# A change to a kernel

A Trainium2 kernel in Tile for eight cores. Each change is traced through the code before it is run; then its result is given, and at the end why.

## The inputs

From the reference program:

~~~python
kernel_name = 'mk_vit_tower_d1_tok_img768_r4_dad0ba'
~~~

The reference program's inputs, by name, type and shape, before any split over the cores:

~~~text
x: bfloat16 [16, 128, 192, 1]
L0_tok_dw_w: bfloat16 [192, 1, 7, 1]
L0_tok_pw_w: bfloat16 [192, 192]
L0_tok_pw_b: bfloat16 [192]
L0_tok_ln_g: bfloat16 [192]
L0_tok_ln_b: bfloat16 [192]
L0_attn_W_attn: bfloat16 [192, 576]
L0_attn_b_attn: bfloat16 [576]
L0_attn_W_proj: bfloat16 [192, 192]
L0_attn_b_proj: bfloat16 [192]
L0_ffn_Wr: bfloat16 [192, 8]
L0_ffn_w1: bfloat16 [8, 192, 768]
L0_ffn_w3: bfloat16 [8, 192, 768]
L0_ffn_w2: bfloat16 [8, 768, 192]
L0_ffn_s1: bfloat16 [192, 768]
L0_ffn_s3: bfloat16 [192, 768]
L0_ffn_s2: bfloat16 [768, 192]
~~~

## The kernel

This version passes the check below. Lines that stand in the diff are not repeated here, as marked.

~~~python
import numpy as np
import ml_dtypes
# ... lines 3 to 8 stand in the diff
ACTF = mybir.ActivationFunctionType
AX = mybir.AxisListType
NE = 8
INNER = 768
D = 192
# ... lines 14 to 391 stand in the diff
~~~

## The check

Each version is built for the chip and then run in the instruction-level simulator with its race detector on. The run must end, and the outputs must be finite and agree with the reference within bounds. A version can fail by a data race, a semaphore race, a deadlock, NaN or inf, wrong values, a read of memory that it has not written, or a refusal by the build. The simulator fills memory that was never written with NaN and refuses most reads of bytes that still belong to an earlier tile. Tile gives a tile its slot at its first write; tiles of one tag take their slots in the order in which the code first writes them, while other ready work may be reordered; a deadlock over slots is found when the kernel is built.

## Change 1, to the kernel above

~~~diff
--- before.py
+++ after.py
@@ -3,6 +3,7 @@
 import concourse.bass as bass
 import concourse.tile as tile
 from concourse import mybir
+from contextlib import ExitStack
 F32 = mybir.dt.float32
 BF = mybir.dt.bfloat16
 ALU = mybir.AluOpType
@@ -14,378 +15,429 @@
 P = 128
 CAP = 640
 NEG = -1.0e30
+SL = 120
 def input_shard_spec():
     return {"x": (("core_a", "core_b", "hbm"), None, None, None)}
 def _consts():
-    ident = np.eye(P)
     tri = (np.arange(P)[:, None] < np.arange(P)[None, :]).astype(np.float64)
     ones = np.ones((P, P))
     mask = np.where(np.arange(P)[None, :] <= np.arange(P)[:, None], 0.0, NEG)
-    iota = np.tile(np.arange(P)[None, :].astype(np.float64), (P, 1))
-    cb = np.concatenate([ident, tri, ones, iota, mask, mask, mask], axis=1)
-    return cb.astype(ml_dtypes.bfloat16)
+    iota = np.tile(np.repeat(np.arange(SL), NE)[None, :].astype(np.float64), (P, 1))
+    c1 = np.concatenate([mask, mask, mask, tri, ones], axis=1)
+    return c1.astype(ml_dtypes.bfloat16), iota.astype(ml_dtypes.bfloat16)
 def kernel(tc: tile.TileContext, ins: dict, outs: list) -> None:
     nc = tc.nc
     V, S, T, G = nc.vector, nc.scalar, nc.tensor, nc.gpsimd
     out = outs[0]
     ins = {k: v[tuple(slice(None) for _ in v.shape)] for k, v in ins.items()}
     x = ins["x"]
-    cb_d = nc.inline_tensor(_consts(), name="cbf")
+    c1_np, iota_np = _consts()
+    cb_d = nc.inline_tensor(c1_np, name="cbf")
+    io_d = nc.inline_tensor(iota_np, name="ciota")
+    idb_d = nc.inline_tensor(np.eye(P).astype(ml_dtypes.bfloat16), name="cidb")
     idf_d = nc.inline_tensor(np.eye(P, dtype=np.float32), name="cidf")
-    from contextlib import ExitStack
     with ExitStack() as st:
         cp = st.enter_context(tc.sbuf_pool(name="const", bufs=1))
         wp = st.enter_context(tc.sbuf_pool(name="wts", bufs=1))
         ap_ = st.enter_context(tc.sbuf_pool(name="acts", bufs=1))
-        wk = st.enter_context(tc.sbuf_pool(name="work", bufs=3))
+        wk = st.enter_context(tc.sbuf_pool(name="work", bufs=4))
         ps = st.enter_context(tc.psum_pool(name="ps", bufs=1))
-        def psA(shape, dt=F32, name="pa"):
-            return ps.tile(shape, dt, tag="A", bufs=3, name=name)
-        def psB(shape, dt=F32, name="pb"):
-            return ps.tile(shape, dt, tag="B", bufs=3, name=name)
+        def psS(shape, dt=F32, name="pS"):
+            return ps.tile(shape, dt, tag="S", bufs=4, name=name)
+        def psT(shape, dt=F32, name="pT"):
+            return ps.tile(shape, dt, tag="T", bufs=2, name=name)
+        def psO(shape, dt=F32, name="pO"):
+            return ps.tile(shape, dt, tag="O", bufs=2, name=name)
         x_sb = cp.tile([P, 2, D], BF, name="x_sb")
         nc.sync.dma_start(out=x_sb[:], in_=x[:, :, :, 0].rearrange("b l d -> l b d"))
-        cb = cp.tile([P, 7 * P], BF, name="cb")
+        identt = cp.tile([P, P], BF, name="ident")
+        nc.scalar.dma_start(out=identt[:], in_=idb_d[:, :])
+        ident = identt[:]
+        dw_sb = cp.tile([96, 2, 7], BF, name="dw_sb")
+        nc.sync.dma_start(out=dw_sb[:], in_=ins["L0_tok_dw_w"].rearrange("(c p) a k b -> p c (a k b)", p=96))
+        pw_sb = cp.tile([96, 2, D], BF, name="pw_sb")
+        nc.scalar.dma_start(out=pw_sb[:], in_=ins["L0_tok_pw_w"].rearrange("(c p) d -> p c d", p=96))
+        pwT = cp.tile([97, 2, D], BF, name="pwT")
+        nc.sync.dma_start(out=pwT[96:97, 1, :], in_=ins["L0_tok_pw_b"].unsqueeze(0))
+        gb = cp.tile([P, 2, D], BF, name="gb")
+        nc.scalar.dma_start(out=gb[:, 0, :], in_=ins["L0_tok_ln_g"].partition_broadcast(P))
+        nc.sync.dma_start(out=gb[:, 1, :], in_=ins["L0_tok_ln_b"].partition_broadcast(P))
+        wa = cp.tile([97, 2, 3 * D], BF, name="wa")
+        nc.scalar.dma_start(out=wa[0:96], in_=ins["L0_attn_W_attn"].rearrange("(c p) n -> p c n", p=96))
+        nc.sync.dma_start(out=wa[96:97, 1, :], in_=ins["L0_attn_b_attn"].unsqueeze(0))
+        cb = cp.tile([P, 5 * P], BF, name="cb")
         nc.scalar.dma_start(out=cb[:], in_=cb_d[:, :])
-        ident = cb[:, 0:P]
-        tri = cb[:, P:2 * P]
-        ones = cb[:, 2 * P:3 * P]
-        iota = cb[:, 3 * P:4 * P]
-        mask3 = cb[:, 4 * P:7 * P]
-        pw_sb = cp.tile([96, 2, D], BF, name="pw_sb")
-        nc.sync.dma_start(out=pw_sb[:], in_=ins["L0_tok_pw_w"].rearrange("(c p) d -> p c d", p=96))
-        dw_sb = cp.tile([96, 2, 7], BF, name="dw_sb")
-        nc.scalar.dma_start(out=dw_sb[:], in_=ins["L0_tok_dw_w"].rearrange("(c p) a k b -> p c (a k b)", p=96))
-        rows = cp.tile([1, 3 * D + 3 * D], BF, name="rows")
-        nc.scalar.dma_start(out=rows[:, 0:D], in_=ins["L0_tok_pw_b"].unsqueeze(0))
-        nc.scalar.dma_start(out=rows[:, D:2 * D], in_=ins["L0_attn_b_proj"].unsqueeze(0))
-        nc.scalar.dma_start(out=rows[:, 3 * D:6 * D], in_=ins["L0_attn_b_attn"].unsqueeze(0))
-        gb = cp.tile([P, 2, D], BF, name="gb")
-        nc.sync.dma_start(out=gb[:, 0, :], in_=ins["L0_tok_ln_g"].partition_broadcast(P))
-        nc.sync.dma_start(out=gb[:, 1, :], in_=ins["L0_tok_ln_b"].partition_broadcast(P))
-        wa = cp.tile([96, 2, 3 * D], BF, name="wa")
-        nc.sync.dma_start(out=wa[:], in_=ins["L0_attn_W_attn"].rearrange("(c p) n -> p c n", p=96))
-        wpj = cp.tile([96, 2, D], BF, name="wpj")
-        nc.sync.dma_start(out=wpj[:], in_=ins["L0_attn_W_proj"].rearrange("(c p) n -> p c n", p=96))
-        wr = cp.tile([96, 2, NE], BF, name="wr")
-        nc.sync.dma_start(out=wr[:], in_=ins["L0_ffn_Wr"].rearrange("(c p) n -> p c n", p=96))
+        mask3 = cb[:, 0:3 * P]
+        tri = cb[:, 3 * P:4 * P]
+        ones = cb[:, 4 * P:5 * P]
+        wpj = cp.tile([97, 2, D], BF, name="wpj")
+        nc.sync.dma_start(out=wpj[0:96], in_=ins["L0_attn_W_proj"].rearrange("(c p) n -> p c n", p=96))
+        nc.sync.dma_start(out=wpj[96:97, 1, :], in_=ins["L0_attn_b_proj"].unsqueeze(0))
+        wr = cp.tile([P, 2, NE], BF, name="wr")
+        nc.sync.dma_start(out=wr[:, 0, :], in_=ins["L0_ffn_Wr"][0:P, :])
+        nc.sync.dma_start(out=wr[0:64, 1, :], in_=ins["L0_ffn_Wr"][P:D, :])
         idf = cp.tile([P, P], F32, name="idf")
-        nc.scalar.dma_start(out=idf[:], in_=idf_d[:, :])
-        s1 = wp.tile([96, 2, INNER], BF, name="s1")
-        s3 = wp.tile([96, 2, INNER], BF, name="s3")
+        nc.sync.dma_start(out=idf[:], in_=idf_d[:, :])
+        iota = cp.tile([P, SL, NE], BF, name="iota")
+        nc.sync.dma_start(out=iota[:].rearrange("p a b -> p (a b)"), in_=io_d[:, :])
+        sA = wp.tile([P, 2, INNER], BF, name="sA")
+        sB = wp.tile([P, INNER], BF, name="sB")
         s2 = wp.tile([P, 6, D], BF, name="s2")
-        nc.sync.dma_start(out=s1[:], in_=ins["L0_ffn_s1"].rearrange("(c p) n -> p c n", p=96))
-        nc.sync.dma_start(out=s3[:], in_=ins["L0_ffn_s3"].rearrange("(c p) n -> p c n", p=96))
+        nc.sync.dma_start(out=sA[:, 0, :], in_=ins["L0_ffn_s1"][0:P, :])
+        nc.sync.dma_start(out=sA[:, 1, :], in_=ins["L0_ffn_s3"][0:P, :])
+        nc.sync.dma_start(out=sB[0:64, :], in_=ins["L0_ffn_s1"][P:D, :])
+        nc.sync.dma_start(out=sB[64:128, :], in_=ins["L0_ffn_s3"][P:D, :])
         nc.sync.dma_start(out=s2[:], in_=ins["L0_ffn_s2"].rearrange("(c p) n -> p c n", p=P))
-        w1, w3, w2 = [], [], []
-        for e in range(NE):
-            a = wp.tile([96, 2, INNER], BF, name=f"w1_{e}")
-            b = wp.tile([96, 2, INNER], BF, name=f"w3_{e}")
-            c = wp.tile([P, 6, D], BF, name=f"w2_{e}")
-            nc.sync.dma_start(out=a[:], in_=ins["L0_ffn_w1"][e].rearrange("(c p) n -> p c n", p=96))
-            nc.sync.dma_start(out=b[:], in_=ins["L0_ffn_w3"][e].rearrange("(c p) n -> p c n", p=96))
-            nc.sync.dma_start(out=c[:], in_=ins["L0_ffn_w2"][e].rearrange("(c p) n -> p c n", p=P))
-            w1.append(a); w3.append(b); w2.append(c)
-        eps1 = cp.tile([P, 1], F32, name="nhalf")
-        G.memset(eps1[:], -0.5)
-        nhalf = eps1
-        def rstd_of(mv, eps, name):
-            r = wk.tile([P, 1], F32, name=name)
-            G.tensor_scalar(r[:], mv[:, 1:2], float(eps), None, op0=ALU.add)
-            G.tensor_tensor(r[:], r[:], nhalf[:], op=ALU.pow)
-            return r
-        diag = cp.tile([96, 14, 96], BF, name="diag")
-        dwf = cp.tile([96, 14], F32, name="dwf")
-        V.tensor_copy(dwf[:], dw_sb[:].rearrange("p c k -> p (c k)"))
-        for i in range(14):
-            (V if i % 2 == 0 else G).tensor_scalar(diag[:, i, :], ident[0:96, 0:96], dwf[:, i:i + 1], None, op0=ALU.mult)
+        wts = {}
+        for e0, e1 in ((0, 2), (2, 4), (4, 8)):
+            n = e1 - e0
+            a1 = wp.tile([P, n, INNER], BF, name=f"a1_{e0}")
+            a3 = wp.tile([P, n, INNER], BF, name=f"a3_{e0}")
+            b = wp.tile([P, n, INNER], BF, name=f"b_{e0}")
+            c = wp.tile([P, n, 6, D], BF, name=f"w2_{e0}")
+            nc.sync.dma_start(out=a1[:], in_=ins["L0_ffn_w1"][e0:e1, 0:P, :].rearrange("e p n -> p e n"))
+            nc.sync.dma_start(out=a3[:], in_=ins["L0_ffn_w3"][e0:e1, 0:P, :].rearrange("e p n -> p e n"))
+            nc.sync.dma_start(out=b[0:64], in_=ins["L0_ffn_w1"][e0:e1, P:D, :].rearrange("e p n -> p e n"))
+            nc.sync.dma_start(out=b[64:128], in_=ins["L0_ffn_w3"][e0:e1, P:D, :].rearrange("e p n -> p e n"))
+            for i in range(n):
+                nc.sync.dma_start(out=c[:, i], in_=ins["L0_ffn_w2"][e0 + i].rearrange("(c p) n -> p c n", p=P))
+                wts[e0 + i] = (a1[:, i, :], a3[:, i, :], b[:, i, :], c[:, i])
+        nhalf = cp.tile([P, 1], F32, name="nhalf")
+        G.memset(nhalf[:], -0.5)
         xT = cp.tile([96, 2, 2, 134], BF, name="xT")
         G.memset(xT[:, :, :, 0:3], 0.0)
         G.memset(xT[:, :, :, 131:134], 0.0)
-        pxT = psA([96, 2, 2, P], BF, name="pxT")
-        for s in range(2):
-            for c in range(2):
-                T.transpose(pxT[:, c, s, :], x_sb[:, s, c * 96:(c + 1) * 96], ident)
+        chi = [ap_.tile([97, 2, P], BF, name=f"chi{s}") for s in range(2)]
+        aT = [ap_.tile([97, 2, P], BF, name=f"aT{s}") for s in range(2)]
+        oT = [ap_.tile([97, 2, P], BF, name=f"oT{s}") for s in range(2)]
+        v_sb = [ap_.tile([P, 12, 17], BF, name=f"v{s}") for s in range(2)]
+        wap = ap_.tile([97, 2, 24, 32], BF, name="wap")
+        for s in range(2):
+            G.memset(chi[s][96:97, 1, :], 1.0)
+        G.memset(wap[:], 0.0)
+        for s in range(2):
+            G.memset(aT[s][96:97, 1, :], 1.0)
+            G.memset(oT[s][96:97, 1, :], 1.0)
+            G.memset(v_sb[s][:, :, 16:17], 1.0)
+        w3p = ap_.tile([P, 2, 2, 64], BF, name="w3p")
+        oh3 = ap_.tile([P, 2, 2, 64], BF, name="oh3")
+        G.memset(w3p[:], 0.0)
+        G.memset(oh3[:], 0.0)
+        def rstd_of(mv, eps, name):
+            r = wk.tile([P, 1], F32, name=name)
+            G.scalar_tensor_tensor(r[:], mv[:, 1:2], float(eps), nhalf[:], op0=ALU.add, op1=ALU.pow)
+            return r
+        def stats(src, name):
+            st6 = wk.tile([P, 6], F32, name="st6" + name)
+            mv = wk.tile([P, 2], F32, name="mv" + name)
+            V.bn_stats(st6[:], src)
+            V.bn_aggr(mv[:], st6[:])
+            return mv
+        diag = cp.tile([96, 14, 96], BF, name="diag")
+        dwv = dw_sb[:].rearrange("p c k -> p (c k)")
+        pxT = []
+        for s in range(2):
+            p_ = psT([96, 2, P], BF, name="pxT")
+            for c in range(2):
+                T.transpose(p_[:, c, :], x_sb[:, s, c * 96:(c + 1) * 96], ident)
+            (S.copy if s == 0 else V.tensor_copy)(xT[:, :, s, 3:131], p_[:])
         for c in range(2):
-            S.copy(xT[:, c, :, 3:131], pxT[:, c, :, :])
-        ppw = psA([96, 2, D], BF, name="ppw")
+            V.tensor_tensor(diag[:, 7 * c:7 * c + 7, :], ident[0:96, 0:96].unsqueeze(1).to_broadcast([96, 7, 96]),
+                            dwv[:, 7 * c:7 * c + 7].unsqueeze(2).to_broadcast([96, 7, 96]), op=ALU.mult)
+        ppw = psT([96, 2, D], BF, name="ppw")
         for c in range(2):
             for ec in range(2):
                 T.transpose(ppw[:, c, ec * 96:(ec + 1) * 96], pw_sb[:, ec, c * 96:(c + 1) * 96], ident[0:96, 0:96])
-        pwT = cp.tile([96, 2, D], BF, name="pwT")
-        V.tensor_copy(pwT[:], ppw[:])
-        chi = cp.tile([96, 2, 2 * P], BF, name="chi")
-        clo = cp.tile([96, 2, 2 * P], BF, name="clo")
+        S.copy(pwT[0:96], ppw[:])
+        clo = []
+        for s in range(2):
+            pc = psS([96, 2, P], name="pc")
+            for c in range(2):
+                for k in range(7):
+                    T.matmul(pc[:, c, :], lhsT=diag[:, c * 7 + k, :], rhs=xT[:, c, s, k:k + P], start=(k == 0), stop=(k == 6))
+            S.copy(chi[s][0:96], pc[:])
+            l = ap_.tile([96, 2, P], BF, name=f"clo{s}")
+            V.tensor_tensor(l[:], pc[:], chi[s][0:96], op=ALU.subtract)
+            clo.append(l)
+        py = []
+        for s in range(2):
+            p_ = psS([P, D], name="py")
+            for c in range(2):
+                kk = 96 + c
+                T.matmul(p_[:], lhsT=chi[s][0:kk, c, :], rhs=pwT[0:kk, c, :], start=(c == 0), stop=False)
+            for c in range(2):
+                T.matmul(p_[:], lhsT=clo[s][:, c, :], rhs=pwT[0:96, c, :], start=False, stop=(c == 1))
+            py.append(p_)
         for c in range(2):
-            pc = psB([96, 2, P], name="pc")
-            for k in range(7):
-                T.matmul(pc[:], lhsT=diag[:, c * 7 + k, :], rhs=xT[:, c, :, k:k + P], start=(k == 0), stop=(k == 6))
-            pcf = pc[:].rearrange("p s t -> p (s t)")
-            S.copy(chi[:, c, :], pcf)
-            V.tensor_tensor(clo[:, c, :], pcf, chi[:, c, :], op=ALU.subtract)
+            kk = 96 + c
+            G.tensor_copy(wap[0:kk, c, :, 0:16], wa[0:kk, c, 0:384].rearrange("p (h i) -> p h i", i=16))
         h = []
-        aT = ap_.tile([96, 2, 2 * P], BF, name="aT")
-        for s in range(2):
-            sl = slice(s * P, (s + 1) * P)
-            py = psA([P, D], name="py")
-            T.matmul(py[:], lhsT=ones[0:1, :], rhs=rows[:, 0:D], start=True, stop=False)
-            for c in range(2):
-                T.matmul(py[:], lhsT=chi[:, c, sl], rhs=pwT[:, c, :], start=False, stop=False)
-                T.matmul(py[:], lhsT=clo[:, c, sl], rhs=pwT[:, c, :], start=False, stop=(c == 1))
-            st6 = wk.tile([P, 6], F32, name="st6")
-            mv = wk.tile([P, 2], F32, name="mv")
-            V.bn_stats(st6[:], py[:])
-            V.bn_aggr(mv[:], st6[:])
+        for s in range(2):
+            mv = stats(py[s][:], "a")
             rs = rstd_of(mv, 1e-6, "rs1")
             t1 = wk.tile([P, D], F32, name="t1")
-            V.scalar_tensor_tensor(t1[:], py[:], mv[:, 0:1], gb[:, 0, :], op0=ALU.subtract, op1=ALU.mult)
+            V.scalar_tensor_tensor(t1[:], py[s][:], mv[:, 0:1], gb[:, 0, :], op0=ALU.subtract, op1=ALU.mult)
             t2 = wk.tile([P, D], F32, name="t2")
             V.scalar_tensor_tensor(t2[:], t1[:], rs[:], gb[:, 1, :], op0=ALU.mult, op1=ALU.add)
             hh = ap_.tile([P, D], F32, name=f"h{s}")
-            V.tensor_scalar(hh[:], t2[:], 0.0, None, op0=ALU.max)
+            S.activation(hh[:], t2[:], ACTF.Relu)
             h.append(hh)
-            st6 = wk.tile([P, 6], F32, name="st6b")
-            mv = wk.tile([P, 2], F32, name="mvb")
-            V.bn_stats(st6[:], hh[:])
-            V.bn_aggr(mv[:], st6[:])
+        for s in range(2):
+            mv = stats(h[s][:], "b")
             rs = rstd_of(mv, 1e-5, "rs2")
             a_sb = wk.tile([P, D], BF, name="a_sb")
-            V.tensor_scalar(a_sb[:], hh[:], mv[:, 0:1], rs[:], op0=ALU.subtract, op1=ALU.mult)
-            pa = psA([96, 2, P], BF, name="paT")
+            V.tensor_scalar(a_sb[:], h[s][:], mv[:, 0:1], rs[:], op0=ALU.subtract, op1=ALU.mult)
+            pa = psT([96, 2, P], BF, name="paT")
             for c in range(2):
                 T.transpose(pa[:, c, :], a_sb[:, c * 96:(c + 1) * 96], ident)
-            S.copy(aT[:, :, sl], pa[:])
-        qk = ap_.tile([P, 6, 2 * P], BF, name="qk")
-        wap = ap_.tile([96, 2, 24, 32], BF, name="wap")
-        G.memset(wap[:], 0.0)
-        for c in range(2):
-            G.tensor_copy(wap[:, c, :, 0:16], wa[:, c, 0:384].rearrange("p (h i) -> p h i", i=16))
-        bap = ap_.tile([1, 24, 32], BF, name="bap")
-        G.memset(bap[:], 0.0)
-        G.tensor_copy(bap[:, :, 0:16], rows[:, 3 * D:3 * D + 384].rearrange("p (h i) -> p h i", i=16))
-        for g in range(6):
-            pq = psB([P, 2 * P], name="pq")
-            T.matmul(pq[:], lhsT=bap[:, 4 * g:4 * g + 4, :].rearrange('p h i -> p (h i)'), rhs=ones2(cb), start=True, stop=False)
-            for c in range(2):
-                T.matmul(pq[:], lhsT=wap[:, c, 4 * g:4 * g + 4, :].rearrange('p h i -> p (h i)'), rhs=aT[:, c, :], start=False, stop=(c == 1))
-            if g % 2 == 0:
-                S.copy(qk[:, g, :], pq[:])
-            else:
-                V.tensor_copy(qk[:, g, :], pq[:])
-        v_sb = ap_.tile([P, 2, D], BF, name="v_sb")
+            S.copy(aT[s][0:96], pa[:])
+        wapf = wap[:].rearrange("p c h i -> p c (h i)")
+        qs, ks = [], []
+        for s in range(2):
+            tl = []
+            for w in range(2):
+                pq = psS([P, 3, P], name="pq")
+                for g in range(3):
+                    for c in range(2):
+                        kk = 96 + c
+                        o = (3 * w + g) * P
+                        T.matmul(pq[:, g, :], lhsT=wapf[0:kk, c, o:o + P], rhs=aT[s][0:kk, c, :], start=(c == 0), stop=(c == 1))
+                t_ = ap_.tile([P, 3, P], BF, name=f"qk{s}{w}")
+                if w == 0:
+                    S.activation(t_[:], pq[:], ACTF.Copy, scale=0.25)
+                else:
+                    V.tensor_copy(t_[:], pq[:])
+                tl.append(t_)
+            qs.append(tl[0])
+            ks.append(tl[1])
+            pv = psT([P, D], name="pv")
+            for c in range(2):
+                kk = 96 + c
+                T.matmul(pv[:], lhsT=aT[s][0:kk, c, :], rhs=wa[0:kk, c, 384:576], start=(c == 0), stop=(c == 1))
+            S.copy(v_sb[s][:, :, 0:16], pv[:].rearrange("p (h i) -> p h i", i=16))
+        fT = ap_.tile([P, 2, 2 * P], BF, name="fT")
+        fTlo = ap_.tile([P, 2, 2 * P], BF, name="fTlo")
+        f_hi = ap_.tile([P, 2, 2 * P], BF, name="f_hi")
+        h2h = ap_.tile([P, 2, D], BF, name="h2h")
+        h2l = ap_.tile([P, 2, D], BF, name="h2l")
         for s in range(2):
             sl = slice(s * P, (s + 1) * P)
-            pv = psA([P, D], name="pv")
-            T.matmul(pv[:], lhsT=ones[0:1, :], rhs=rows[:, 3 * D + 384:3 * D + 576], start=True, stop=False)
-            for c in range(2):
-                T.matmul(pv[:], lhsT=aT[:, c, sl], rhs=wa[:, c, 384:576], start=False, stop=(c == 1))
-            S.copy(v_sb[:, s, :], pv[:])
-        f32s, fhi = [], []
-        fT = ap_.tile([96, 2, 2 * P], BF, name="fT")
-        fTlo = ap_.tile([96, 2, 2 * P], BF, name="fTlo")
-        f_hi = ap_.tile([P, 2, D], BF, name="f_hi")
-        h2 = []
-        for s in range(2):
-            sl = slice(s * P, (s + 1) * P)
-            rsum = wk.tile([P, 12], F32, name="rsum")
-            po = ps.tile([P, 12, 16], F32, tag="O", bufs=2, name="po")
+            po = psO([P, 12, 17], name="po")
             for j in range(4):
-                sc = psB([P, 3, P], name="sc")
+                sc = psS([P, 3, P], name="sc")
                 T.matmul(sc[:], lhsT=ident, rhs=mask3.rearrange("p (a b) -> p a b", a=3), start=True, stop=False)
                 for g in range(3):
-                    T.matmul(sc[:, g, :], lhsT=qk[32 * j:32 * j + 16, g, sl], rhs=qk[32 * j:32 * j + 16, 3 + g, sl],
+                    T.matmul(sc[:, g, :], lhsT=qs[s][32 * j:32 * j + 16, g, :], rhs=ks[s][32 * j:32 * j + 16, g, :],
                              start=False, stop=(g == 2))
                 nm = wk.tile([P, 3], F32, name="nm")
-                V.tensor_reduce(nm[:], sc[:], axis=AX.X, op=ALU.max)
-                nm2 = wk.tile([P, 3], F32, name="nm2")
-                V.tensor_scalar(nm2[:], nm[:], -0.25, None, op0=ALU.mult)
+                V.tensor_reduce(nm[:], sc[:], axis=AX.X, op=ALU.max, negate=True)
                 pr = wk.tile([P, 3, P], BF, name="pr")
                 for g in range(3):
-                    S.activation(pr[:, g, :], sc[:, g, :], ACTF.Exp, bias=nm2[:, g:g + 1], scale=0.25,
-                                 accum_out=rsum[:, 4 * g + j:4 * g + j + 1])
-                pt = psA([P, 3, P], BF, name="pt")
+                    S.activation(pr[:, g, :], sc[:, g, :], ACTF.Exp, bias=nm[:, g:g + 1], scale=1.0)
+                pt = psT([P, 3, P], BF, name="pt")
                 for g in range(3):
                     T.transpose(pt[:, g, :], pr[:, g, :], ident)
                 prT = wk.tile([P, 3, P], BF, name="prT")
                 V.tensor_copy(prT[:], pt[:])
                 for g in range(3):
                     hd = 4 * g + j
-                    T.matmul(po[:, hd, :], lhsT=prT[:, g, :], rhs=v_sb[:, s, hd * 16:(hd + 1) * 16], start=True, stop=True)
+                    T.matmul(po[:, hd, :], lhsT=prT[:, g, :], rhs=v_sb[s][:, hd, :], start=True, stop=True)
             rr = wk.tile([P, 12], F32, name="rr")
-            V.reciprocal(rr[:], rsum[:])
+            V.reciprocal(rr[:], po[:, :, 16])
             o_sb = wk.tile([P, 12, 16], BF, name="o_sb")
-            V.tensor_tensor(o_sb[:], po[:], rr[:].unsqueeze(2).to_broadcast([P, 12, 16]), op=ALU.mult)
-            poT = psA([96, 2, P], BF, name="poT")
+            V.tensor_tensor(o_sb[:], po[:, :, 0:16], rr[:].unsqueeze(2).to_broadcast([P, 12, 16]), op=ALU.mult)
+            poT = psT([96, 2, P], BF, name="poT")
             of = o_sb[:].rearrange("p a b -> p (a b)")
             for c in range(2):
                 T.transpose(poT[:, c, :], of[:, c * 96:(c + 1) * 96], ident)
-            oT = wk.tile([96, 2, P], BF, name="oT")
-            S.copy(oT[:], poT[:])
-            pj = psA([P, D], name="pj")
-            T.matmul(pj[:], lhsT=ones[0:1, :], rhs=rows[:, D:2 * D], start=True, stop=False)
-            for c in range(2):
-                T.matmul(pj[:], lhsT=oT[:, c, :], rhs=wpj[:, c, :], start=False, stop=(c == 1))
+            S.copy(oT[s][0:96], poT[:])
+            pj = psT([P, D], name="pj")
+            for c in range(2):
+                kk = 96 + c
+                T.matmul(pj[:], lhsT=oT[s][0:kk, c, :], rhs=wpj[0:kk, c, :], start=(c == 0), stop=(c == 1))
             hh = ap_.tile([P, D], F32, name=f"h2_{s}")
             V.tensor_tensor(hh[:], h[s][:], pj[:], op=ALU.add)
-            h2.append(hh)
-            st6 = wk.tile([P, 6], F32, name="st6c")
-            mv = wk.tile([P, 2], F32, name="mvc")
-            V.bn_stats(st6[:], hh[:])
-            V.bn_aggr(mv[:], st6[:])
+            mv = stats(hh[:], "c")
             rs = rstd_of(mv, 1e-5, "rs3")
-            ff = wk.tile([P, D], F32, name="ff")
-            V.tensor_scalar(ff[:], hh[:], mv[:, 0:1], rs[:], op0=ALU.subtract, op1=ALU.mult)
-            G.tensor_copy(f_hi[:, s, :], ff[:])
-            pf = psA([96, 2, P], F32, name="pf")
-            for c in range(2):
-                T.transpose(pf[:, c, :], ff[:, c * 96:(c + 1) * 96], idf[:])
+            ff = wk.tile([P, 2 * P], F32, name="ff")
+            V.tensor_scalar(ff[:, 0:D], hh[:], mv[:, 0:1], rs[:], op0=ALU.subtract, op1=ALU.mult)
+            V.tensor_copy(ff[:, D:2 * P], ff[:, P:D])
+            pf = psT([P, 2, P], F32, name="pf")
+            for c in range(2):
+                T.transpose(pf[:, c, :], ff[:, c * P:(c + 1) * P], idf[:])
             S.copy(fT[:, :, sl], pf[:])
             V.tensor_tensor(fTlo[:, :, sl], pf[:], fT[:, :, sl], op=ALU.subtract)
+            G.tensor_copy(f_hi[:, s, :], ff[:])
+            G.tensor_copy(h2h[:, s, :], hh[:])
+            G.tensor_tensor(h2l[:, s, :], hh[:], h2h[:, s, :], op=ALU.subtract)
+        pl = psT([P, 2, NE], name="pl")
+        for s in range(2):
+            sl = slice(s * P, (s + 1) * P)
+            T.matmul(pl[:, s, :], lhsT=fT[:, 0, sl], rhs=wr[:, 0, :], start=True, stop=False)
+            T.matmul(pl[:, s, :], lhsT=fT[0:64, 1, sl], rhs=wr[0:64, 1, :], start=False, stop=False)
+            T.matmul(pl[:, s, :], lhsT=fTlo[:, 0, sl], rhs=wr[:, 0, :], start=False, stop=False)
+            T.matmul(pl[:, s, :], lhsT=fTlo[0:64, 1, sl], rhs=wr[0:64, 1, :], start=False, stop=True)
+        lg = ap_.tile([P, 2, NE], F32, name="lg")
+        V.tensor_copy(lg[:], pl[:])
+        m8 = ap_.tile([P, 2, 8], F32, name="m8")
+        for s in range(2):
+            V.max(m8[:, s, :], lg[:, s, :])
+        mk = ap_.tile([P, 2, NE], BF, name="mk")
+        V.tensor_tensor(mk[:], lg[:], m8[:, :, 1:2].to_broadcast([P, 2, NE]), op=ALU.is_ge)
+        pp = psT([P, 2, NE], name="pp")
+        T.matmul(pp[:], lhsT=tri, rhs=mk[:], start=True, stop=False)
+        T.matmul(pp[:, 1, :], lhsT=ones, rhs=mk[:, 0, :], start=False, stop=True)
+        off = ap_.tile([P, 2, NE], F32, name="off")
+        V.tensor_scalar(off[:], mk[:], -1000.0, 1000.0, op0=ALU.mult, op1=ALU.add)
+        posm = ap_.tile([P, 2, NE], BF, name="posm")
+        V.tensor_tensor(posm[:], pp[:], off[:], op=ALU.add)
+        Dh = ap_.tile([P, 2, SL, NE], BF, name="Dh")
+        HS = SL // 2
+        for hf in range(2):
+            for s in range(2):
+                V.tensor_tensor(Dh[:, s, hf * HS:(hf + 1) * HS, :], iota[:, hf * HS:(hf + 1) * HS, :],
+                                posm[:, s, :].unsqueeze(1).to_broadcast([P, HS, NE]), op=ALU.is_equal)
+        lgm = wk.tile([P, 2, NE], F32, name="lgm")
+        V.tensor_tensor(lgm[:], lg[:], m8[:, :, 0:1].to_broadcast([P, 2, NE]), op=ALU.subtract)
+        pe = wk.tile([P, 2, NE], F32, name="pe_")
+        S.activation(pe[:], lgm[:], ACTF.Exp)
+        def gate_up(w1a, w3a, wb, ra, rb, dst, n):
+            for c0 in range(0, 6, 3 if 3 * n <= 512 else 2):
+                per = 3 if 3 * n <= 512 else 2
+                pg = psS([P, per, n], name="pg")
+                pu = psS([P, per, n], name="pu")
+                for i in range(per):
+                    o = slice((c0 + i) * P, (c0 + i + 1) * P)
+                    T.matmul(pg[:, i, :], lhsT=w1a[:, o], rhs=ra, start=True, stop=False)
+                    T.matmul(pu[:, i, :], lhsT=w3a[:, o], rhs=ra, start=True, stop=False)
+                    T.matmul(pg[:, i, :], lhsT=wb[0:64, o], rhs=rb[0:64], start=False, stop=True)
+                    T.matmul(pu[:, i, :], lhsT=wb[64:128, o], rhs=rb[64:128], start=False, stop=True)
+                sg = wk.tile([P, per, n], BF, name="sg")
+                S.activation(sg[:], pg[:], ACTF.Silu)
+                V.tensor_tensor(dst[:, c0:c0 + per, :], sg[:], pu[:], op=ALU.mult)
+        sact = ap_.tile([P, 6, 2 * P], BF, name="sact")
+        gate_up(sA[:, 0, :], sA[:, 1, :], sB[:], fT[:, 0, :], fT[:, 1, :], sact, 2 * P)
+        xe = ap_.tile([P, 2, NE, SL], BF, name="xe")
+        Dhf = Dh[:].rearrange("p s a e -> p s (a e)")
+        for hf in range(2):
+            for c in range(2):
+                px = psT([P, HS, NE], name="px")
+                for s in range(2):
+                    T.matmul(px[:].rearrange("p a e -> p (a e)"), lhsT=f_hi[:, s, c * P:(c + 1) * P],
+                             rhs=Dhf[:, s, hf * HS * NE:(hf + 1) * HS * NE], start=(s == 0), stop=(s == 1))
+                (S.copy if c == 0 else V.tensor_copy)(xe[:, c, :, hf * HS:(hf + 1) * HS], px[:].rearrange("p a e -> p e a"))
+        z = wk.tile([P, 2], F32, name="z")
+        V.tensor_reduce(z[:], pe[:], axis=AX.X, op=ALU.add)
+        V.reciprocal(z[:], z[:])
+        pn = wk.tile([P, 2, NE], F32, name="pn")
+        V.tensor_tensor(pn[:], pe[:], z[:].unsqueeze(2).to_broadcast([P, 2, NE]), op=ALU.mult)
+        V.tensor_tensor(pn[:], pn[:], mk[:], op=ALU.mult)
+        dn = wk.tile([P, 2], F32, name="dn")
+        V.tensor_reduce(dn[:], pn[:], axis=AX.X, op=ALU.add)
+        V.tensor_scalar(dn[:], dn[:], 1e-9, None, op0=ALU.max)
+        V.reciprocal(dn[:], dn[:])
         Wt = ap_.tile([P, 2, NE], F32, name="Wt")
-        oh = ap_.tile([P, 2, 2, NE], BF, name="oh")
-        wsel = ap_.tile([P, 2, 2], F32, name="wsel")
-        mk = ap_.tile([P, 2, NE], BF, name="mk")
-        for s in range(2):
-            sl = slice(s * P, (s + 1) * P)
-            pl = psB([P, NE], name="pl")
-            for c in range(2):
-                T.matmul(pl[:], lhsT=fT[:, c, sl], rhs=wr[:, c, :], start=(c == 0), stop=False)
-                T.matmul(pl[:], lhsT=fTlo[:, c, sl], rhs=wr[:, c, :], start=False, stop=(c == 1))
-            lg = wk.tile([P, NE], F32, name="lg")
-            V.tensor_copy(lg[:], pl[:])
-            m8 = wk.tile([P, 8], F32, name="m8")
-            V.max(m8[:], lg[:])
-            for k in range(2):
-                V.tensor_scalar(oh[:, s, k, :], lg[:], m8[:, k:k + 1], None, op0=ALU.is_equal)
-            V.tensor_tensor(mk[:, s, :], oh[:, s, 0, :], oh[:, s, 1, :], op=ALU.add)
-            nm = wk.tile([P, 1], F32, name="nml")
-            V.tensor_scalar(nm[:], m8[:, 0:1], -1.0, None, op0=ALU.mult)
-            pe = wk.tile([P, NE], F32, name="pe_")
-            z = wk.tile([P, 1], F32, name="z")
-            S.activation(pe[:], lg[:], ACTF.Exp, bias=nm[:], scale=1.0, accum_out=z[:])
-            V.reciprocal(z[:], z[:])
-            p8 = wk.tile([P, 8], F32, name="p8")
-            V.tensor_scalar(pe[:], pe[:], z[:], None, op0=ALU.mult)
-            V.max(p8[:], pe[:])
-            dn = wk.tile([P, 1], F32, name="dn")
-            V.tensor_scalar(dn[:], p8[:, 0:1], p8[:, 1:2], 1e-9, op0=ALU.add, op1=ALU.max)
-            V.reciprocal(dn[:], dn[:])
-            V.tensor_scalar(wsel[:, s, :], p8[:, 0:2], dn[:], None, op0=ALU.mult)
-            V.scalar_tensor_tensor(Wt[:, s, :], pe[:], dn[:], mk[:, s, :], op0=ALU.mult, op1=ALU.mult)
-        pp = psB([P, 2, NE], name="pp")
-        T.matmul(pp[:, 0, :], lhsT=tri, rhs=mk[:, 0, :], start=True, stop=True)
-        T.matmul(pp[:, 1, :], lhsT=tri, rhs=mk[:, 1, :], start=True, stop=False)
-        T.matmul(pp[:, 1, :], lhsT=ones, rhs=mk[:, 0, :], start=False, stop=True)
-        posm = ap_.tile([P, 2, NE], F32, name="posm")
-        t3 = wk.tile([P, 2, NE], F32, name="t3")
-        V.tensor_scalar(t3[:], mk[:], -1000.0, 1000.0, op0=ALU.mult, op1=ALU.add)
-        V.tensor_tensor(posm[:], pp[:], t3[:], op=ALU.add)
-        Dh = ap_.tile([P, 2, NE, P], BF, name="Dh")
-        xe = ap_.tile([96, 2, NE, P], BF, name="xe")
-        for eg in range(2):
-            for e in range(4 * eg, 4 * eg + 4):
-                for s in range(2):
-                    V.tensor_scalar(Dh[:, s, e, :], iota, posm[:, s, e:e + 1], None, op0=ALU.is_equal)
-            for c in range(2):
-                px = psB([96, 4, P], name="px")
-                for s in range(2):
-                    T.matmul(px[:], lhsT=f_hi[:, s, c * 96:(c + 1) * 96], rhs=Dh[:, s, 4 * eg:4 * eg + 4, :],
-                             start=(s == 0), stop=(s == 1))
-                (S.copy if c == 0 else V.tensor_copy)(xe[:, c, 4 * eg:4 * eg + 4, :], px[:])
-        w3p = ap_.tile([P, 2, 3, NE], BF, name="w3p")
+        V.tensor_tensor(Wt[:], pn[:], dn[:].unsqueeze(2).to_broadcast([P, 2, NE]), op=ALU.mult)
         r1 = wk.tile([P, 2, NE], F32, name="r1")
-        V.tensor_copy(w3p[:, :, 0, :], Wt[:])
-        V.tensor_tensor(r1[:], Wt[:], w3p[:, :, 0, :], op=ALU.subtract)
-        V.tensor_copy(w3p[:, :, 1, :], r1[:])
-        V.tensor_tensor(w3p[:, :, 2, :], r1[:], w3p[:, :, 1, :], op=ALU.subtract)
-        oh3 = ap_.tile([P, 2, 2, 3, NE], BF, name="oh3")
-        for q in range(3):
-            V.tensor_copy(oh3[:, :, :, q, :], oh[:])
-        pw3 = psA([24, 2, P], BF, name="pw3")
-        for s in range(2):
-            T.transpose(pw3[:, s, :], w3p[:, s, :, :].rearrange("p q e -> p (q e)"), ident)
-        wmine = ap_.tile([24, 2 * P], BF, name="wmine")
-        S.copy(wmine[:], pw3[:].rearrange("p s t -> p (s t)"))
-        wall = ap_.tile([24, 8, 2 * P], BF, name="wall")
+        V.tensor_copy(w3p[:, :, 0, 0:8], Wt[:])
+        V.tensor_tensor(r1[:], Wt[:], w3p[:, :, 0, 0:8], op=ALU.subtract)
+        V.tensor_copy(w3p[:, :, 0, 8:16], r1[:])
+        V.tensor_tensor(w3p[:, :, 0, 16:24], r1[:], w3p[:, :, 0, 8:16], op=ALU.subtract)
+        V.tensor_copy(w3p[:, :, 1, 0:24], w3p[:, :, 0, 0:24])
+        pw3 = psO([P, 2, P], BF, name="pw3")
+        for s in range(2):
+            T.transpose(pw3[:, s, :], w3p[:, s].rearrange("p k e -> p (k e)"), ident)
+        wmine = ap_.tile([88, 2 * P], BF, name="wmine")
+        V.tensor_copy(wmine[:], pw3[0:88].rearrange("p s t -> p (s t)"))
+        wall = ap_.tile([88, 8, 2 * P], BF, name="wall")
         with tc.collective(replica_groups=[list(range(8))], shared_outs=[wall[:]], sems=1) as cc:
             (recv,) = cc.sems
             inc = cc.remote_dma_broadcast_einops(wall[:], wmine[:], remote_sem=recv, repeat="R p f -> S p R f")
             cc.wait_inc(recv, inc, acquire=[wall[:]])
-        poh = psA([24, 2, 2, P], BF, name="poh")
-        for s in range(2):
-            for k in range(2):
-                T.transpose(poh[:, s, k, :], oh3[:, s, k, :, :].rearrange("p q e -> p (q e)"), ident)
-        ohT = ap_.tile([24, 2, 2, P], BF, name="ohT")
-        S.copy(ohT[:], poh[:])
+        oh = ap_.tile([P, 2, 2, NE], F32, name="oh")
+        for k in range(2):
+            V.tensor_tensor(oh[:, :, k, :], lg[:], m8[:, :, k:k + 1].to_broadcast([P, 2, NE]), op=ALU.is_equal)
+        for q in range(3):
+            G.tensor_copy(oh3[:, :, :, 8 * q:8 * q + 8], oh[:])
+        wtmp = wk.tile([P, 2, 2, NE], F32, name="wtmp")
+        for k in range(2):
+            V.tensor_tensor(wtmp[:, :, k, :], oh[:, :, k, :], Wt[:], op=ALU.mult)
+        wsel = ap_.tile([P, 2, 2], F32, name="wsel")
+        V.tensor_reduce(wsel[:], wtmp[:], axis=AX.X, op=ALU.add)
+        nwsel = ap_.tile([P, 2], F32, name="nwsel")
+        V.tensor_scalar(nwsel[:], wsel[:, :, 1], -1.0, None, op0=ALU.mult)
+        poh = psO([P, 2, P], BF, name="poh")
+        for s in range(2):
+            T.transpose(poh[:, s, :], oh3[:, s].rearrange("p k e -> p (k e)"), ident)
+        ohT = ap_.tile([P, 2, P], BF, name="ohT")
+        V.tensor_copy(ohT[:], poh[:])
         wallf = wall[:].rearrange("p r t -> p (r t)")
         cnt = ap_.tile([P, 2, 2, 4], F32, name="cnt")
-        for s in range(2):
+        def rank_piece(s, q):
+            pk = [psO([P, 512], name=f"prank{k}") for k in range(2)]
             for k in range(2):
-                for q in range(4):
-                    pr_ = psA([P, 512], name="prank")
-                    T.matmul(pr_[:], lhsT=ohT[:, s, k, :], rhs=wallf[:, q * 512:(q + 1) * 512], start=True, stop=True)
-                    junk = wk.tile([P, 512], BF, name="junk")
-                    V.tensor_scalar(junk[:], pr_[:], wsel[:, s, k:k + 1], None, op0=ALU.is_gt, op1=ALU.add,
-                                    accum_out=cnt[:, s, k, q:q + 1])
-        rank = wk.tile([P, 2, 2], F32, name="rank")
-        V.tensor_reduce(rank[:], cnt[:], axis=AX.X, op=ALU.add)
-        vw = wk.tile([P, 2, 2], F32, name="vw")
-        V.tensor_scalar(vw[:], rank[:], float(CAP), None, op0=ALU.is_lt)
-        V.tensor_tensor(vw[:], vw[:], wsel[:], op=ALU.mult)
-        Wv = ap_.tile([P, 2, NE], F32, name="Wv")
-        for s in range(2):
-            V.tensor_scalar(Wv[:, s, :], oh[:, s, 0, :], vw[:, s, 0:1], None, op0=ALU.mult)
-            V.scalar_tensor_tensor(Wv[:, s, :], oh[:, s, 1, :], vw[:, s, 1:2], Wv[:, s, :], op0=ALU.mult, op1=ALU.add)
-        Dw = ap_.tile([P, 2, NE, P], BF, name="Dw")
-        C = ap_.tile([P, 2, NE, P], BF, name="C")
-        for s in range(2):
+                b = 64 * k
+                T.matmul(pk[k][:], lhsT=ohT[b:b + 24, s, :], rhs=wallf[b:b + 24, q * 512:(q + 1) * 512], start=True, stop=True)
+            junk = wk.tile([P, 512], BF, name="junk")
+            V.tensor_scalar(junk[:], pk[0][:], wsel[:, s, 0:1], None, op0=ALU.is_gt, op1=ALU.add,
+                            accum_out=cnt[:, s, 0, q:q + 1])
+            junk2 = wk.tile([P, 512], BF, name="junk2")
+            S.activation(junk2[:], pk[1][:], ACTF.Sign, bias=nwsel[:, s:s + 1], scale=1.0, accum_out=cnt[:, s, 1, q:q + 1])
+        C = ap_.tile([SL, NE, 2 * P], BF, name="C")
+        def build_C():
+            rank = wk.tile([P, 2, 2], F32, name="rank")
+            V.tensor_reduce(rank[:], cnt[:], axis=AX.X, op=ALU.add)
+            V.tensor_scalar(rank[:, :, 1], rank[:, :, 1], 2047.0, 0.5, op0=ALU.add, op1=ALU.mult)
+            vw = wk.tile([P, 2, 2], F32, name="vw")
+            V.scalar_tensor_tensor(vw[:], rank[:], CAP - 0.25, wsel[:], op0=ALU.is_lt, op1=ALU.mult)
+            Wv = wk.tile([P, 2, 2, NE], F32, name="Wv")
+            V.tensor_tensor(Wv[:], oh[:], vw[:].unsqueeze(3).to_broadcast([P, 2, 2, NE]), op=ALU.mult)
+            Wb = wk.tile([P, 2, NE], BF, name="Wb")
+            V.tensor_tensor(Wb[:], Wv[:, :, 0, :], Wv[:, :, 1, :], op=ALU.add)
+            Dw = ap_.tile([P, 2, SL, NE], BF, name="Dw")
+            for s in range(2):
+                V.tensor_tensor(Dw[:, s], Dh[:, s], Wb[:, s, :].unsqueeze(1).to_broadcast([P, SL, NE]), op=ALU.mult)
+                for hf in range(2):
+                    pC = psO([SL, 4, P], BF, name="pC")
+                    for e4 in range(4):
+                        T.transpose(pC[:, e4, :], Dw[:, s, :, 4 * hf + e4], ident)
+                    (S.copy if hf == 0 else V.tensor_copy)(C[:, 4 * hf:4 * hf + 4, s * P:(s + 1) * P], pC[:])
+        eo = ap_.tile([SL, NE, D], BF, name="eo")
+        acts = {}
+        def second(e):
+            peo = psT([SL, D], name="peo")
+            for ic in range(6):
+                T.matmul(peo[:], lhsT=acts[e][:, ic, :], rhs=wts[e][3][:, ic, :], start=(ic == 0), stop=(ic == 5))
+            S.copy(eo[:, e, :], peo[:])
+        for e in range(NE):
+            act = wk.tile([P, 6, SL], BF, name="act")
+            acts[e] = act
+            w1a, w3a, wb, _ = wts[e]
+            gate_up(w1a, w3a, wb, xe[:, 0, e, :], xe[:, 1, e, :], act, SL)
+            if e >= 1:
+                second(e - 1)
+            if 2 <= e <= 5:
+                for i in (0, 1):
+                    u = 2 * (e - 2) + i
+                    rank_piece(u // 4, u % 4)
+            if e == 6:
+                build_C()
+        second(NE - 1)
+        o_out = ap_.tile([P, 2, D], BF, name="o_out")
+        for j in range(2):
+            pO = psO([P, D], name="pO")
+            for s in range(2):
+                T.matmul(pO[64 * s:64 * s + 64, :], lhsT=ident[:, j::2], rhs=h2h[:, s, :], start=True, stop=False)
+                T.matmul(pO[64 * s:64 * s + 64, :], lhsT=ident[:, j::2], rhs=h2l[:, s, :], start=False, stop=False)
+            for ic in range(6):
+                T.matmul(pO[:], lhsT=sact[:, ic, j::2], rhs=s2[:, ic, :], start=False, stop=False)
             for e in range(NE):
-                V.tensor_scalar(Dw[:, s, e, :], iota, posm[:, s, e:e + 1], Wv[:, s, e:e + 1], op0=ALU.is_equal, op1=ALU.mult)
-            for hf in range(2):
-                pC = psA([P, 4, P], BF, name="pC")
-                for e4 in range(4):
-                    T.transpose(pC[:, e4, :], Dw[:, s, 4 * hf + e4, :], ident)
-                S.copy(C[:, s, 4 * hf:4 * hf + 4, :], pC[:])
-        sact = ap_.tile([P, 6, 2 * P], BF, name="sact")
-        def ffn_half(wa1, wa3, rhs_of, dst, hf, n):
-            per = 512 // n
-            per = 3 if per >= 3 else per
-            for c0 in range(0, 6, per):
-                pg = psB([P, per, n], name="pg")
-                pu = psB([P, per, n], name="pu")
-                for i in range(per):
-                    ic = c0 + i
-                    for c in range(2):
-                        T.matmul(pg[:, i, :], lhsT=wa1[:, c, ic * P:(ic + 1) * P], rhs=rhs_of(c), start=(c == 0), stop=(c == 1))
-                    for c in range(2):
-                        T.matmul(pu[:, i, :], lhsT=wa3[:, c, ic * P:(ic + 1) * P], rhs=rhs_of(c), start=(c == 0), stop=(c == 1))
-                sg = wk.tile([P, per, n], BF, name="sg")
-                S.activation(sg[:], pg[:], ACTF.Silu)
-                V.tensor_tensor(dst[:, c0:c0 + per, :], sg[:], pu[:], op=ALU.mult)
-        ffn_half(s1, s3, lambda c: fT[:, c, :], sact, 0, 2 * P)
-        eo = ap_.tile([P, NE, D], BF, name="eo")
-        for e in range(NE):
-            act = wk.tile([P, 6, P], BF, name="act")
-            ffn_half(w1[e], w3[e], lambda c: xe[:, c, e, :], act, 0, P)
-            peo = psA([P, D], name="peo")
-            for ic in range(6):
-                T.matmul(peo[:], lhsT=act[:, ic, :], rhs=w2[e][:, ic, :], start=(ic == 0), stop=(ic == 5))
-            S.copy(eo[:, e, :], peo[:])
-        o_out = ap_.tile([P, 2, D], BF, name="o_out")
-        for s in range(2):
-            sl = slice(s * P, (s + 1) * P)
-            pO = ps.tile([P, D], F32, tag="O", bufs=2, name="pO")
-            for ic in range(6):
-                T.matmul(pO[:], lhsT=sact[:, ic, sl], rhs=s2[:, ic, :], start=(ic == 0), stop=False)
-            for e in range(NE):
-                T.matmul(pO[:], lhsT=C[:, s, e, :], rhs=eo[:, e, :], start=False, stop=(e == NE - 1))
-            V.tensor_tensor(o_out[:, s, :], h2[s][:], pO[:], op=ALU.add)
+                T.matmul(pO[:], lhsT=C[:, e, j::2], rhs=eo[:, e, :], start=False, stop=(e == NE - 1))
+            (S.copy if j == 0 else V.tensor_copy)(o_out[:, j, :], pO[:])
         every = ap_.tile([P, 8, 2 * D], BF, name="every")
         with tc.collective(replica_groups=[list(range(8))], shared_outs=[every[:]], sems=1) as cc:
             (recv,) = cc.sems
             inc = cc.remote_dma_broadcast_einops(every[:], o_out[:].rearrange("p s d -> p (s d)"), remote_sem=recv,
                                                  repeat="R p f -> S p R f")
             cc.wait_inc(recv, inc, acquire=[every[:]])
-        nc.sync.dma_start(out=out[:, :, :].rearrange("(r s) p d -> p r s d", s=2), in_=every[:].rearrange("p r (s d) -> p r s d", s=2))
-def ones2(cb):
-    return cb[0:1, 2 * P:2 * P + 1].to_broadcast([1, 2 * P])
+        nc.sync.dma_start(out=out[:, :, :].flatten().rearrange("(r p f) -> p r f", r=8, p=P), in_=every[:])
~~~

### Trace

1. The hunks in order.
   - `ExitStack` moves to the top, and `SL = 120` is new.
   - `_consts` returns [mask×3, tri, ones] plus an iota of slot numbers repeated 8 times.
   - PSUM tags become S (4), T (2) and O (2). `work` goes to 4 bufs.
   - Biases move from `rows` into row 96 of `pwT`, `wa`, `wpj`.
   - FFN weights split 128+64: `sA`/`sB` and `a1`/`a3`/`b`, with w1 rows 128–191 at partitions 0–63 and w3 rows at 64–127.
   - `diag` becomes two broadcast multiplies, and `rstd_of` one Pool instruction.
   - q is pre-scaled by 0.25. The row sum comes from a ones column in `v_sb`.
   - `ff`, `f_hi`, `fT` widen to 256 features.
   - Router, dispatch (`Dh`, `xe`), weight exchange (`wall` on 88 rows), rank, `C`, the expert loop, the `pO` sum and the output layout are rewritten.

2. PSUM space. Tags take 4+2+2 = 8 banks, exactly 8. Per-partition bytes of the largest tiles are: `pq`/`sc` 3·128·4 = 1536; `pg` at n=256 has 3·256 = 768 > 512, so per=2 and 2048; at n=120, 3·120·4 = 1440; `px` 60·8·4 = 1920; `prank` 2048; `po` 12·17·4 = 816. All fit one bank. SBUF: expert weights are 8·(3·1536+2304) = 55,296 bytes, and the other large tiles are a few KiB each, far from 208 KiB.

3. Bias rows: is row 96 of chunk 0 read unwritten? `kk = 96 + c` reads 96 rows for c=0 and 97 for c=1. For c=1, `chi[s][96:97, 1, :]` is memset to 1.0 and `pwT[96:97, 1, :]` is loaded by DMA. `aT`/`wa` and `oT`/`wpj` have the same pair. `wap` is fully zeroed before the copy of `wa[0:kk, c, 0:384]`. The low part reads `pwT[0:96]` only. `wr[64:128, 1]` is never written, but reads use `wr[0:64, 1, :]`. Every byte read has a writer.

4. Slots in the front part. S order is `pc`0, `pc`1, `py`0, `py`1, then `pq`. The `pc` slots free after the `clo` subtracts, which need nothing from `pq`. `py` lives until `t1`, independent of later S tiles. T holds `pxT`, `pxT`, `ppw`, each released by one copy. No cycle forms.

5. Accumulation in shared banks. `pc[:, c, :]`, `pq[:, g, :]` and `pl[:, s, :]` each finish one group before the next start. The Trainium skill on PSUM says a start clears the bits of the whole bank but leaves the data, so finished columns stay. `pp[:]` starts once for both s, and `pp[:, 1, :]` adds `ones`·mk0 where bits are set. `po` has single-matmul groups.

6. Attention. The mask is added unscaled and q carries 0.25, so `bias=nm` with `scale=1.0` and `negate=True` gives exp(sc − max). Column 16 of each 17-column head sums the probabilities, matching `po[:, :, 16]`. `v_sb[s][:, :, 16:17]` is memset and the rest copied. Every causal row has at least one unmasked key, so the reciprocal is finite. Question: do T and O tiles lock? Per s, T carries `pt` four times, `poT`, `pj`, `pf`, while O carries one `po`, released by `o_sb`. `po` needs `pt`, but no `pt` waits on a later O. Closed.

7. Widened features. `ff[:, D:2*P]` copies `ff[:, P:D]`, 64 columns each. So chunk 1 of `fT` holds features 128–191 on partitions 0–63 and again on 64–127. `wb[0:64]` meets `rb[0:64]` for w1, and `wb[64:128]` meets `rb[64:128]` for w3. Both operands of each matmul start at the same partition. Do two row tiles share a bank? The row-0 tile writes `pg` and the row-64 tile writes `pu`, separate tiles and hence separate banks. The next matmul into `pg` uses all 128 rows.

8. Router and dispatch. `posm` is bf16: selected positions up to 255 are exact integers, and unselected ones lie near 1000 or above, never below 120. `Dh[p,s,a,e]` is 1 where position equals a. `px` covers 480 columns, hf=0 slots 0–59, hf=1 slots 60–119, written to `xe[:, c, :, 0:60]` and `60:120`. So all of `xe` is written. Does 120 slots suffice? 256 tokens with two choices over 8 experts average 64. A token at position 120 or more would be dropped silently. The printed lines give no router counts, so this stays a risk on the input data; 120 is nearly double the mean, against 128 before.

9. Weight exchange. `w3p` is zeroed, then columns 0–23 of k=0 and k=1 get the three bf16 parts. The transpose puts them at rows 0–23 and 64–87, and `pw3[0:88]` covers both. `oh3` has the same layout. All 88 rows are written. `rank_piece` uses `ohT[b:b+24]` with `wallf[b:b+24]`, b = 0 and 64, into two O tiles. Order in O after the `po` tiles is `pw3`, `poh`, pairs of `prank`, `pC`, `pO`; each pair is drained by its Vector or Scalar read. `wait_inc` with `acquire=[wall[:]]` orders the reads.

10. Rank by Sign. For k=1 the sum is g − l over 2048 tokens. With only itself equal, l = 2047 − g, so sum = 2g − 2047 and (sum + 2047)·0.5 = g. The threshold 639.75 agrees with g < 640. Self equality needs hi+mid+lo to reproduce the fp32 weight; three 8-bit parts give 24 bits, and `wsel` is a sum with seven zeros. Should a low bit be lost, rank shifts by 0.5, which matters only at the capacity boundary. u = 2(e−2)+i runs 0..7 over e = 2..5, so all of `cnt` is written before `build_C` at e=6.

11. Experts. `act` has 4 buffers, and `second(e-1)` follows `gate_up` of e, so two are live. `peo` is [120,192], `eo` has 120 rows. `Dw[:, s, :, e]` is [128,120] at step 8, transposed to `pC` [120,128]. `C[:, e, j::2]` has K=120 and meets `eo[:, e, :]`. `acts[6]` and `acts[7]` are consumed by the last two `second` calls before `pO`.

12. Final sum. Does the s=1 start erase s=0? Starts go to partitions 0–63 and 64–127, which are different quadrants, and the Trainium skill on PSUM confines the clear to written quadrants. Both halves then hold set bits for the full-height matmuls. Partition i holds token 2i+j: `ident[:, j::2]` gives it per half, `sact[:, ic, j::2]` and `C[:, e, j::2]` over 256 columns agree. Output p·384 + j·192 + d inside core r is token 2p+j. `h2h + h2l` carries the residual.

13. Operand legality. Pool's compute calls are `memset`, `G.scalar_tensor_tensor`, `tensor_copy` and `tensor_tensor`, all on SBUF tiles (such as `mv`, `nhalf`, `wa`, `ff`, `hh`, `oh`), so no PSUM touch. The Trainium skill does not list the Pool form of `scalar_tensor_tensor`; no printed line refuses it. Two-input Vector instructions such as `diag` and `Dw` start at partition 0 on both sides. Bf16 PSUM outputs are transposes only.

14. Weighing. No race, unwritten read or slot cycle was found. The remaining risks are the 120-slot limit and acceptance of the Pool instruction. The riskiest new access is the split start in `pO`, closed by `pO[64 * s:64 * s + 64, :]` falling on whole quadrants. The forecast is a pass.

Verdict before the run: it passes the check (chance of passing: 77 in 100).

### Result

The version was refused by the build.

~~~text
ValueError: I-274: Engine Pool is invalid for TensorScalarPtr instruction. Must be DVE. A scalar_tensor_tensor runs only on the Vector engine (DVE), and the compiler refuses the program. Use nc.vector.scalar_tensor_tensor
~~~

## Trying a fix

The message says that a scalar_tensor_tensor was issued on Pool and that this instruction runs only on the Vector engine. The refused line is `G.scalar_tensor_tensor(r[:], mv[:, 1:2], float(eps), nhalf[:], op0=ALU.add, op1=ALU.pow)` in `rstd_of`, because `G` is `nc.gpsimd`. The change fused two Pool instructions of the kernel that passes into this one; step 13 saw the form and let it through. All other printed scalar_tensor_tensor calls use `V`, so this is the only place with the slip. A repair has to give `(var + eps)` to the power -0.5 in legal instructions. The former pair, `G.tensor_scalar` and then `G.tensor_tensor`, was accepted with the same operands. Moving the fused form to `V` would follow the hint, but no printed line shows Vector accepting `ALU.pow`, so the pair is the surer choice.

~~~diff
--- before.py
+++ after.py
@@ -126,5 +126,6 @@
         def rstd_of(mv, eps, name):
             r = wk.tile([P, 1], F32, name=name)
-            G.scalar_tensor_tensor(r[:], mv[:, 1:2], float(eps), nhalf[:], op0=ALU.add, op1=ALU.pow)
+            G.tensor_scalar(r[:], mv[:, 1:2], float(eps), None, op0=ALU.add)
+            G.tensor_tensor(r[:], r[:], nhalf[:], op=ALU.pow)
             return r
         def stats(src, name):
~~~

Both restored Pool instructions passed the build before, with the same [P, 1] fp32 operands and the same `ALU.pow`. The second waits for the first through the tile `r`, and no new tile or slot appears. The refusal stopped the version before the simulator ran, so a later fault may still show: the 120-slot limit, the negated reduce, the half-height starts in `pO`, or the rank by Sign. The trace found none of these broken, so a pass is likely. Chance of passing: 75 in 100.

The patched version passed the check.

The run confirms the cause: with the Pool pair back, the build accepts `rstd_of`, and the simulator finds no race or value fault in the rest; the patched version was not run on a chip. The patch cures the fault for the check and adds no order beyond the second instruction's need for `r`. It gives up one part of the change, the single-instruction `rstd_of`. No other printed line needs mending.

## Why change 1 failed

The rule that decides the case comes from the build's message: a scalar_tensor_tensor may be issued on the Vector engine only. Shapes, memory and values play no part. Before the change these lines were safe because `rstd_of` held no such instruction: the add and the power were two separate Pool instructions. The helper is called for `rs1`, `rs2` and `rs3`, once per `s`, so the one line would issue six such instructions; the message reports the refusal once.

On a chip. The build refuses this version, so no program exists and nothing reaches a chip.

The trace in hindsight. Step 13 went wrong. It named `G.scalar_tensor_tensor`, checked that its operands lie in SBUF, and closed that point with "no printed line refuses it". The lack of a refusal was taken as permission. The diff showed the warning: the old code used two Pool instructions for the same formula, and each other `scalar_tensor_tensor` stood on `V`. Knowledge of the engine rule would then have settled it. Step 14 kept the Pool instruction as a remaining risk but still forecast a pass.

Step 2's 55,296 bytes is right: 8·(3·1536 + 2304). Step 13 is right that two-input Vector instructions start at partition 0 "on both sides": it names only two, and the others in the changed kernel do as well. The 120-slot limit named as a risk is also in the patched version, which passed, so it did no harm on the inputs of the check.

To carry over. When a change issues a new kind of instruction on Pool, for example by fusing two Pool instructions into one, check that Pool accepts that instruction itself, beyond where its operands lie; a scalar_tensor_tensor must be issued on the Vector engine.
